# Conditioned convolution, gated feed-forward and attention-weighted expert layers on 32x512 sequences

A Trainium2 kernel in raw Bass, and a series of changes to it. Each change is traced through the code, then its result is given.

The input of 32 samples, 32 channels and 512 positions is handled as eight tiles of 128 rows, in two halves of four tiles. Five engine programs run side by side in one block, and only explicit semaphores order them. PSUM is divided into four accumulator banks `D`, two banks `U` and two banks `M`, and `mm3` forms a product from high and low `F32R` parts. Each half goes through the convolution, the gate, the squared-ReLU `up` chunks, the latent path and the `down` accumulation. Each tile of the second layer is then mixed, scored, combined and added to `X` by `finish`, after which `sync` stores it.

## The inputs

The reference program's inputs, by name, type and shape:

~~~text
x: float32 [32, 32, 512]
cond_128: float32 [32, 128]
fside_S_0: float32 [32]
L0_cond_weight: float32 [32, 8, 9]
L0_cond_c_weight: float32 [32, 128]
L0_ffn_gate_w: float32 [512, 8]
L0_ffn_up_w: float32 [512, 1024]
L0_ffn_down_w: float32 [1024, 512]
L0_ffn_fc1_w: float32 [512, 256]
L0_ffn_fc2_w: float32 [256, 512]
L0_ffn_expert_w: float32 [256, 256]
L0_ffn_ln_gamma: float32 [512]
L0_ffn_ln_beta: float32 [512]
L1_cond_W0: float32 [128, 128]
L1_cond_b0: float32 [128]
L1_cond_W1: float32 [128, 128]
L1_cond_b1: float32 [128]
L1_cond_W2: float32 [128, 8]
L1_cond_b2: float32 [8]
L1_cond_weight: float32 [8, 32, 32, 1]
L1_cond_bias_k: float32 [8, 32]
L1_ffn_W: float32 [512, 512]
L1_ffn_b: float32 [512]
L1_ffn_Wq: float32 [256, 512]
L1_ffn_Wk: float32 [256, 512]
L1_ffn_A: float32 [8, 16, 512]
L1_ffn_Bm: float32 [8, 512, 16]
~~~

## The kernel

This version passes the check below. Parts that the changes do not touch are left out, as marked.

~~~python
import math
from contextlib import ExitStack
import concourse.bass as bass
from concourse import mybir
F32 = mybir.dt.float32
F32R = mybir.dt.float32r
ALU = mybir.AluOpType
ACT = mybir.ActivationFunctionType
AX_X = mybir.AxisListType.X
P = 128
BANK = 512
def bass_adaln_ffn(
    nc: bass.Bass,
    x: bass.AP,
    cond_128: bass.AP,
    fside_S_0: bass.AP,
    L0_cond_weight: bass.AP,
    L0_cond_c_weight: bass.AP,
    L0_ffn_gate_w: bass.AP,
    L0_ffn_up_w: bass.AP,
    L0_ffn_down_w: bass.AP,
    L0_ffn_fc1_w: bass.AP,
# ... lines 23 to 41 left out
):
    N, C, L = x.shape
    CD = cond_128.shape[1]
    INT = L0_ffn_up_w.shape[1]
    LAT = L0_ffn_fc1_w.shape[1]
    NE = L0_ffn_gate_w.shape[1]
    KT = L0_cond_weight.shape[2]
    CG = L0_cond_weight.shape[1]
    KE, CHID = L1_cond_W2.shape[1], L1_cond_W0.shape[1]
    E, R, _ = L1_ffn_A.shape
    DK = L1_ffn_Wq.shape[0] // E
    EPS = 1e-5
    SPT = P // C
    TILES = N // SPT
    HALVES = 2
    TPH = TILES // HALVES
    NPH = N // HALVES
    TOKH = TPH * P
    PH = L // P
    IC = INT // P
    LC = LAT // P
    G = C // CG
    QW = E * DK
    HH = E * R // 2
    EH = E // 2
    QKW = QW + HH
    NWIN = 3
    XW = P + 2
    NR = 3
    SCALE = 1.0 / math.sqrt(DK)
# ... lines 72 to 74 left out
    with ExitStack() as ctx:
        def sb(name, shape, dt=F32, scope=ctx):
            return scope.enter_context(nc.sbuf_tensor(name, shape, dt))
        def sem(name):
            return ctx.enter_context(nc.semaphore(name))
        PS = ctx.enter_context(nc.psum_tensor("PS", [P, 8, BANK], F32))
        D = [PS[:, b, :] for b in range(4)]
        U = [PS[:, 4, :], PS[:, 5, :]]
        M = [PS[:, 6, :], PS[:, 7, :]]
        QK = [(U[0], U[1]), (M[0], M[1])]
# ... lines 85 to 87 left out
        X = sb("X", [P, TILES, L])
        XS = sb("XS", [P, NPH, XW])
# ... lines 90 to 103 left out
        B0 = sb("B0", [P, N * C])
        B1 = sb("B1", [P, N * C])
        BD = sb("BD", [P, TILES, P])
        H_hi = sb("H_hi", [P, PH, TOKH], F32R)
        H_lo = sb("H_lo", [P, PH, TOKH], F32R)
        tf = sb("tf", [P, 2, PH, P])
        sbc = sb("sbc", [P, TOKH])
        top = sb("top", [P, TPH, 8])
        ssum = sb("ssum", [P, TPH])
        ssum_hi = sb("ssum_hi", [P, TPH], F32R)
        ssum_lo = sb("ssum_lo", [P, TPH], F32R)
        st6 = sb("st6", [P, 2, 6])
        mv = sb("mv", [P, TPH, 2])
        ve = sb("ve", [P, TPH])
        nhalf = sb("nhalf", [P, 1])
        rstd = sb("rstd", [P, TPH])
        qk_raw = sb("qk_raw", [P, PH, 2, QW])
        qs = sb("qs", [P, QW])
        pr = sb("pr", [P, QW])
        hw = sb("hw", [P, P])
# ... lines 124 to 127 left out
            def se(name, shape):
                return sb(name, shape, F32, early)
# ... lines 130 to 152 left out
            wk = sb("wk", [KE, C, C], F32, later)
            prod1 = sb("prod1", [KE, N, C], F32, later)
            prod0 = sb("prod0", [CD, N, C], F32, later)
            agg = prod0[0:C]
        ring_last = sb("ring_last", [P, 2, TOKH], F32R)
        R_hi = [ring[:, 0, 0], ring[:, 1, 0], ring_last[:, 0]]
        R_lo = [ring[:, 0, 1], ring[:, 1, 1], ring_last[:, 1]]
        lat_hi = sb("lat_hi", [P, LC, TOKH], F32R)
        lat_lo = sb("lat_lo", [P, LC, TOKH], F32R)
        diag_hi, diag_lo = lat_hi[:, 0], lat_hi[:, 1]
        with ExitStack() as raw:
            up_raw = sb("up_raw", [P, PH, INT], F32, raw)
            dn_raw = sb("dn_raw", [P, IC, L], F32, raw)
            fc_raw = sb("fc_raw", [P, PH, LAT], F32, raw)
            fc2 = sb("fc2", [P, LC, L], F32, raw)
        qkT_hi = sb("qkT_hi", [P, PH, 2, QKW], F32R)
        qkT_lo = sb("qkT_lo", [P, PH, 2, QKW], F32R)
        wT_hi = sb("wT_hi", [P, PH, L], F32R)
        wT_lo = sb("wT_lo", [P, PH, L], F32R)
# ... lines 172 to 253 left out
        s_gate = sem("s_gate")
        s_logit = sem("s_logit")
        s_gT = sem("s_gT")
        s_gTs = sem("s_gTs")
        s_gp = sem("s_gp")
        s_top = sem("s_top")
        s_sum = sem("s_sum")
        s_sumh = sem("s_sumh")
        s_suml = sem("s_suml")
        s_diag = sem("s_diag")
        s_diagl = sem("s_diagl")
        s_sbp = sem("s_sbp")
        s_sb = sem("s_sb")
        s_latp = sem("s_latp")
        s_lats = sem("s_lats")
        s_lath = sem("s_lath")
        s_lat = sem("s_lat")
        s_upp = sem("s_upp")
        s_relu = sem("s_relu")
        s_sq = sem("s_sq")
# ... lines 274 to 306 left out
        NG = 2 * PH + 2
        def wg_src(g):
            if g < PH:
                return qk_raw[:, g]
            if g < 2 * PH:
                return w_raw[:, g - PH]
            return a_raw.rearrange("p c (a q) -> p c a q", a=2) if g == 2 * PH else b_raw
        def wg_dst(g, hi):
            if g < PH:
                return (qkT_hi if hi else qkT_lo)[:, g, :, 0:QW]
            if g < 2 * PH:
                return (wT_hi if hi else wT_lo)[:, g - PH]
            if g == 2 * PH:
                return (qkT_hi if hi else qkT_lo)[:, :, :, QW:QKW]
            return (bT_hi if hi else bT_lo)[:]
        def wg_turned(g):
            flat = fc_raw[:].rearrange("p a b -> p (a b)") if g < G0 else qk_raw[:].rearrange("p c a q -> p (c a q)")
            n = (fc_raw.shape[1] * fc_raw.shape[2] if g < G0 else PH * L) // L
            v = flat[:, g % n * L:(g % n + 1) * L]
            if g < PH:
                return v.rearrange("p (a q) -> p a q", a=2)
            return v.rearrange("p (c a q) -> p c a q", c=PH, a=2) if g == 2 * PH else v
        def groups_after(h, c):
            if h == 0:
                return [c - PH] if c >= PH else []
            return {4: [G0], 5: [G0 + 1, G0 + 2], 6: [G0 + 3, G0 + 4], 7: [G0 + 5]}.get(c, [])
        def conv_bank(T):
            return ((U[0], U[1], D[2], D[3]), (U[0], U[1], M[0], M[1]))[T // TPH][T % TPH]
        def mix_bank(T):
            return (M[T] if T < 2 else D[T % TPH]).rearrange("p (c t) -> p c t", c=PH)
        def bcast_mid(ap, n):
            return ap.unsqueeze(1).broadcast_to([ap.shape[0], n, *ap.shape[1:]])
        def down_done(eng, i):
            h, c = divmod(i, IC)
            if c == IC - 1:
                eng.wait_ge(s_ffn, TPH * (h + 1))
            else:
                eng.wait_ge(s_down, h * (IC - 1) + c + 1)
        XPARTS = [(0, 1), (1, 2), (2, TPH), (TPH, TILES)]
        def phase_copies(eng, t0, t1):
            for s in range(SPT):
                for j in range(PH):
                    if (PH * s + j < 10) == (eng is nc.vector):
                        last = phase_copy(eng, s, j, t0, t1)
            return last
        def phase_copy(eng, s, j, t0, t1):
            src = X[C * s:C * (s + 1), t0:t1, :].rearrange("p t (m j) -> p t m j", j=PH)[:, :, :, j]
            a, b = t0 % TPH, (t1 - 1) % TPH + 1
            dst = XS[C * j:C * (j + 1), a * SPT:b * SPT, 1:1 + P]\
                .rearrange("p (t s) m -> p t s m", s=SPT)[:, :, s]
            if eng is nc.vector:
                return nc.vector.tensor_copy(dst, src)
            return nc.scalar.activation(dst, src, ACT.Copy)
        @block.sync
        def _(sp):
            def load_x(i):
                t0, t1 = XPARTS[i]
                sp.dma_start(X[:, t0:t1, :], xt_dram[:, t0:t1, :]).then_inc(ld_x[i], 16)
            load_x(0)
            sp.dma_start(c_nat[:], cond_128).then_inc(ld_c, 16)
            load_x(1)
            load_x(2)
            sp.dma_start(fsb[:], fside_S_0.partition_broadcast(P)).then_inc(ld_fs, 16)
            sp.dma_start(exraw[:], L0_ffn_expert_w.rearrange("(c p) m -> p c m", p=P)).then_inc(ld_ex, 16)
            for dst, src in ((W0, L1_cond_W0), (W1, L1_cond_W1), (W2, L1_cond_W2), (bk, L1_cond_bias_k)):
                sp.dma_start(dst[:], src).then_inc(ld_cond, 16)
            for dst, src in ((b0, L1_cond_b0), (b1, L1_cond_b1)):
                sp.dma_start(dst[:], src.rearrange("(p a) -> p a", a=1)).then_inc(ld_cond, 16)
            sp.dma_start(b2[:], L1_cond_b2.partition_broadcast(N)).then_inc(ld_cond, 16)
            sp.dma_start(wk[:], L1_cond_weight.rearrange("k o i a -> k o (i a)")).then_inc(ld_cond, 16)
            sp.dma_start(fc2[:], L0_ffn_fc2_w.rearrange("(c p) l -> p c l", p=P)).then_inc(ld_fc2, 16)
            sp.dma_start(gate[:], L0_ffn_gate_w.rearrange("(m p) e -> m p e", p=PH)).then_inc(ld_gate, 16)
            upv = L0_ffn_up_w.rearrange("(m p) i -> m p i", p=PH)
            sp.dma_start(up_raw[:, :, 0:INT // 2], upv[:, :, 0:INT // 2]).then_inc(ld_up[0], 16)
            sp.dma_start(fc_raw[:], L0_ffn_fc1_w.rearrange("(m p) i -> m p i", p=PH)).then_inc(ld_fc, 16)
            sp.dma_start(up_raw[:, :, INT // 2:INT], upv[:, :, INT // 2:INT]).then_inc(ld_up[1], 16)
            dnv = L0_ffn_down_w.rearrange("(c p) l -> p c l", p=P)
            for i in range(2):
                cs = slice(i * IC // 2, (i + 1) * IC // 2)
                sp.dma_start(dn_raw[:, cs, :], dnv[:, cs, :]).then_inc(ld_dn[i], 16)
            load_x(3)
            sp.dma_start(gamma[:], L0_ffn_ln_gamma.partition_broadcast(P)).then_inc(ld_gb, 16)
            sp.dma_start(rowb[:], L0_ffn_ln_beta.partition_broadcast(P)).then_inc(ld_gb, 16)
            def load_blocks(dst, w, sem_):
                wv = w.rearrange("(j c) (p a r) -> a p c j r", c=C, p=PH, r=C)
                for a in range(PH):
                    for p in range(PH):
                        sp.dma_start(dst[C * a:C * (a + 1), p].rearrange("c (j r) -> c j r", r=C), wv[a, p])\
                            .then_inc(sem_, 16)
            for i, w in enumerate((L1_ffn_Wq, L1_ffn_Wk)):
                load_blocks(qk_raw[:, :, i], w, ld_qk)
            sp.wait_ge(s_conv, TILES)
            load_blocks(w_raw, L1_ffn_W, ld_w)
            sp.wait_ge(s_H, TILES)
            load_blocks(a_raw, L1_ffn_A.rearrange("e r l -> (e r) l"), ld_ab)
            epb = C // R
            for a in range(PH):
                for e in range(epb):
                    bv = L1_ffn_Bm[a * epb + e].rearrange("(j c) r -> c j r", c=C)
                    sp.dma_start(b_raw[C * a:C * (a + 1)].rearrange("c (j e r) -> c j e r", e=epb, r=R)[:, :, e], bv)\
                        .then_inc(ld_ab, 16)
            sp.wait_ge(s_xb, TILES)
            sp.dma_start(rowb[:], L1_ffn_b.partition_broadcast(P)).then_inc(ld_b, 16)
            for T in range(TILES):
                sp.wait_ge(s_fin, T + 1)
                sp.dma_start(out_dram[:, T, :], X[:, T, :]).then_inc(s_out, 16)
            sp.wait_ge(s_out, 16 * TILES)
        @block.gpsimd
        def _(pool):
            nc.gpsimd.memset(ident[:], 0.0).then_inc(s_ident, 1)
            nc.gpsimd.memset(wc_pad[:], 0.0).then_inc(s_zero, 1)
            pool.wait_ge(s_ident, 1)
            nc.gpsimd.affine_select(out=ident[:], in_=ident[:], compare_op=ALU.not_equal, fill=1.0, base=0,
                                    pattern=[[-1, P]], channel_multiplier=1).then_inc(s_ident, 1)
            nc.gpsimd.memset(gmask[:], 1.0).then_inc(s_gmask, 1)
            pool.wait_ge(s_gmask, 1)
            nc.gpsimd.affine_select(out=gmask[:], in_=gmask[:], compare_op=ALU.is_ge, fill=0.0, base=0,
                                    pattern=[[-CG, G]], channel_multiplier=1).then_inc(s_gmask, 1)
            pool.wait_ge(s_gmask, 2)
            nc.gpsimd.affine_select(out=gmask[:], in_=gmask[:], compare_op=ALU.is_ge, fill=0.0, base=CG - 1,
                                    pattern=[[CG, G]], channel_multiplier=-1).then_inc(s_gmask, 1)
            nc.gpsimd.memset(XS[:, :, 0:1], 0.0)
            nc.gpsimd.memset(XS[:, :, XW - 1:XW], 0.0).then_inc(s_zero, 1)
            pool.wait_ge(s_cT, 1)
            nc.gpsimd.tensor_tensor(prod0[:], bcast_mid(cwT[:], N), cT[:].unsqueeze(2).broadcast_to([CD, N, C]),
                                    ALU.mult).then_inc(s_prod0, 1)
            nc.gpsimd.memset(nhalf[:], -0.5)
            nc.gpsimd.memset(gate_hl[:].bitcast(mybir.dt.uint32), 0).then_inc(s_gatez, 1)
            nc.gpsimd.memset(BD[:], 0.0).then_inc(s_zero, 1)
            pool.wait_ge(s_fc2h, 1)
            nc.gpsimd.tensor_tensor(fc2_lo, fc2[:], fc2_hi.bitcast(F32), ALU.subtract).then_inc(s_fc2, 1)
            pool.wait_ge(s_fch, 1)
            nc.gpsimd.tensor_tensor(fc_lo[:], fc_raw[:], fc_hi[:].bitcast(F32), ALU.subtract).then_inc(s_fc, 1)
            def split_dn(c):
                pool.wait_ge(s_dnh, c + 1)
                nc.gpsimd.tensor_tensor(dn_lo[:, c, :], dn_raw[:, c, :], dn_hi[:, c, :].bitcast(F32),
                                        ALU.subtract).then_inc(s_dn, 1)
            split_dn(0)
            pool.wait_ge(s_zero, 3)
            pool.wait_ge(s_agg, 2)
            pool.wait_ge(s_dn, 1)
            for s in range(SPT):
                if s:
                    pool.wait_ge(s_BD, s)
                nc.gpsimd.tensor_copy(BD[C * s:C * (s + 1), :, C * s:C * (s + 1)],
                                      agg.rearrange("p o (t s) -> p s t o", s=SPT)[:, s]).then_inc(s_BD, 1)
            pool.wait_ge(s_BD, SPT)
            def add_beta(T):
                if T == 0:
                    pool.wait_ge(ld_gb, 32)
                if T % TPH == 0:
                    pool.wait_ge(xs_v, 3 + T // TPH)
                    pool.wait_ge(xs_a, 3 + T // TPH)
                nc.gpsimd.tensor_tensor(X[:, T, :], X[:, T, :], rowb[:], ALU.add).then_inc(s_xb, 1)
            def norm_scale(T):
                t = T % TPH
                pool.wait_ge(s_mv, T + 1)
                if T >= TPH:
                    pool.wait_ge(s_x1, T - TPH + 1)
                nc.gpsimd.tensor_scalar(ve[:, t:t + 1], mv[:, t, 1:2], EPS, 1.0, ALU.add, ALU.mult)\
                    .then_inc(s_ve, 1)
                pool.wait_ge(s_ve, T + 1)
                nc.gpsimd.tensor_tensor(rstd[:, t:t + 1], ve[:, t:t + 1], nhalf[:], ALU.pow).then_inc(s_rstd, 1)
            def add_bias(h):
                for t in range(TPH):
                    T = h * TPH + t
                    pool.wait_ge(s_yp, T + 1)
                    nc.gpsimd.tensor_tensor(X[:, T, :], X[:, T, :], rowb[:], ALU.add).then_inc(s_x1b, 1)
            def group_split(g):
                pool.wait_ge(s_wgh, g + 1)
                nc.gpsimd.tensor_tensor(wg_dst(g, False), wg_turned(g), wg_dst(g, True).bitcast(F32), ALU.subtract)\
                    .then_inc(s_wg, 1)
# ... lines 479 to 496 left out
        def _(act):
            act.dma_start(wc_nat[:], L0_cond_weight).then_inc(ld_wc, 16)
            act.dma_start(cw_nat[:], L0_cond_c_weight).then_inc(ld_c, 16)
            act.wait_ge(s_ones, 1)
            nc.scalar.activation(ones_r[:], ones[:], ACT.Copy).then_inc(s_ones, 1)
            def shift_copies(i):
                act.wait_ge(ld_x[i], 16)
                phase_copies(nc.scalar, *XPARTS[i]).then_inc(xs_a, 1)
            def split_up(c):
                act.wait_ge(ld_up[c // (IC // 2)], 16)
                nc.scalar.activation(up_hi[:, c], up_raw[:, :, c * P:(c + 1) * P], ACT.Copy).then_inc(s_uph, 1)
            def split_dn(c):
                act.wait_ge(ld_dn[c // (IC // 2)], 16)
                nc.scalar.activation(dn_hi[:, c, :], dn_raw[:, c, :], ACT.Copy).then_inc(s_dnh, 1)
            def split_H(T):
                t = T % TPH
                act.wait_ge(s_tf, T + 1)
                nc.scalar.activation(H_hi[:, :, t * P:(t + 1) * P], tf[:, T % 2], ACT.Copy).then_inc(s_Hh, 1)
            def up_relu(i):
                act.wait_ge(s_upp, i + 1)
                if i:
                    act.wait_ge(s_sq, i)
                nc.scalar.activation(relu[:], U[i % 2], ACT.Relu).then_inc(s_relu, 1)
            def up_split(i):
                act.wait_ge(s_sq, i + 1)
                if i >= NR:
                    down_done(act, i - NR)
                nc.scalar.activation(R_hi[i % NR], U[i % 2], ACT.Copy).then_inc(s_Rh, 1)
            def scale_rows(h):
                act.wait_ge(s_sbp, h + 1)
                nc.scalar.activation(sbc[:], M[0], ACT.Copy).then_inc(s_sb, 1)
            def diag_low(h):
                act.wait_ge(s_suml, h + 1)
                for t in range(TPH):
                    last = nc.scalar.activation(diag_lo[:, t * P:(t + 1) * P], ident[:], ACT.Copy,
                                                scale=ssum_lo[:, t:t + 1].bitcast(F32))
                last.then_inc(s_diagl, 1)
            def gate_copy(h):
                act.wait_ge(s_gT, h + 1)
                if h:
                    act.wait_ge(s_lats, LC)
                nc.scalar.activation(sbc[0:2 * NE, :], M[0][0:2 * NE, :], ACT.Copy).then_inc(s_gTs, 1)
            def lat_split(n):
                act.wait_ge(s_lats, n + 1)
                if n == 0:
                    act.wait_ge(s_BD, SPT)
                nc.scalar.activation(lat_hi[:, n % LC], M[(n + 1) % LC], ACT.Copy).then_inc(s_lath, 1)
            def group_split(g):
                act.wait_ge(s_wgt, g + 1)
                nc.scalar.activation(wg_dst(g, True), wg_turned(g), ACT.Copy).then_inc(s_wgh, 1)
            for i in range(3):
                shift_copies(i)
            act.wait_ge(s_prod0, 1)
            nc.scalar.activation(prod0_hi, prod0[:].rearrange("d n o -> d (n o)"), ACT.Copy).then_inc(s_prod0h, 1)
            act.wait_ge(s_exTp, 1)
            nc.scalar.activation(exT_hi.rearrange("p c m -> p (c m)"), M[1], ACT.Copy).then_inc(s_exTh, 1)
            act.wait_ge(ld_fc2, 16)
            nc.scalar.activation(fc2_hi, fc2[:], ACT.Copy).then_inc(s_fc2h, 1)
            act.wait_ge(ld_cond, 16 * 8)
            act.wait_ge(s_c1p, 1)
# ... lines 557 to 573 left out
            act.wait_ge(s_gatez, 1)
            nc.scalar.activation(gate_hl[:, :, 0:NE], gate[:], ACT.Copy).then_inc(s_gateh, 1)
            act.wait_ge(ld_fc, 16)
            nc.scalar.activation(fc_hi[:], fc_raw[:], ACT.Copy).then_inc(s_fch, 1)
            split_up(2)
            split_up(3)
            split_up(4)
            act.wait_ge(s_prod1, 1)
            nc.scalar.activation(prod1_hi, prod1[:].rearrange("k n o -> k (n o)"), ACT.Copy).then_inc(s_prod1h, 1)
            def make_B1():
                for i in range(2):
                    act.wait_ge(s_B1p, i + 1)
                    nc.scalar.activation(B1[:, i * BANK:(i + 1) * BANK], D[2 + i], ACT.Copy).then_inc(s_B1, 1)
            for h in range(HALVES):
                i0 = h * IC
# ... lines 589 to 592 left out
                if h == 0:
                    gate_copy(h)
                    up_split(i0)
                else:
                    up_split(i0)
                    gate_copy(h)
                up_relu(i0 + 1)
                if h == 0:
                    split_dn(0)
                diag_low(h)
                if h == 0:
                    make_B1()
                scale_rows(h)
                up_split(i0 + 1)
                if h == 0:
                    split_up(5)
                up_relu(i0 + 2)
                up_split(i0 + 2)
                for n in range(LC):
                    if h == 0:
                        split_dn(1 + n)
                        split_up(6 + n)
                    lat_split(h * LC + n)
# ... lines 616 to 625 left out
            def y_split(T):
                t = T % TPH
                act.wait_ge(s_yb, T + 1)
                nc.scalar.activation(H_hi[:, :, t * P:(t + 1) * P],
                                     mix_bank(T), ACT.Copy).then_inc(s_Yh, 1)
            def q_copy(T):
                act.wait_ge(s_qkp, T + 1)
                if T:
                    act.wait_ge(s_pr, T)
                nc.scalar.activation(qs[:], QK[T % 2][0][:, 0:QW], ACT.Copy).then_inc(s_q, 1)
            def exp_scores(T):
                act.wait_ge(s_nmx, T + 1)
                nc.scalar.activation(sm[:, T % 2, 2, :], sm[:, T % 2, 0, :], ACT.Exp, scale=SCALE,
                                     bias=sm[:, T % 2, 1, 1:2], accum_out=sm[:, T % 2, 3, 0:1]).then_inc(s_e, 1)
            def hw_split(T):
                act.wait_ge(s_hwp, T + 1)
                if T >= 2:
                    act.wait_ge(s_res, T - 1)
                nc.scalar.activation(hwT_hi[:, T % 2], QK[T % 2][0][:, 0:P], ACT.Copy).then_inc(s_hwh, 1)
            y_split(0)
            y_split(1)
# ... lines 647 to 657 left out
                y_split(T + 3)
            _, b, c, d = range(TILES - 4, TILES)
            hw_split(b)
            q_copy(c)
            exp_scores(c)
            q_copy(d)
            exp_scores(d)
            hw_split(c)
            hw_split(d)
        @block.vector
        def _(dve):
            def shift_copies(i):
                dve.wait_ge(ld_x[i], 16)
                phase_copies(nc.vector, *XPARTS[i]).then_inc(xs_v, 1)
            def split_up(c):
                dve.wait_ge(s_uph, c + 1)
                nc.vector.tensor_tensor(up_lo[:, c], up_raw[:, :, c * P:(c + 1) * P], up_hi[:, c].bitcast(F32),
                                        ALU.subtract).then_inc(s_up, 1)
            def add_ctx(T):
                dve.wait_ge(s_conv, T + 1)
                if T == 0:
                    dve.wait_ge(s_B0, 2)
                if T >= 2:
                    dve.wait_ge(s_H, T - 1)
                nc.vector.tensor_tensor(
                    tf[:, T % 2].rearrange("m p (n o) -> m n p o", o=C),
                    conv_bank(T).rearrange("m (n p o) -> m n p o", n=SPT, p=PH),
                    B0[:, T * P:(T + 1) * P].rearrange("m (n o) -> m n o", o=C).unsqueeze(2)
                    .broadcast_to([P, SPT, PH, C]), ALU.add).then_inc(s_tf, 1)
            def split_H(T):
                t = T % TPH
                dve.wait_ge(s_Hh, T + 1)
                hs = slice(t * P, (t + 1) * P)
                nc.vector.tensor_tensor(H_lo[:, :, hs], tf[:, T % 2], H_hi[:, :, hs].bitcast(F32),
                                        ALU.subtract).then_inc(s_H, 1)
            def gate_sum(h):
                dve.wait_ge(s_gp, h + 1)
                parts = M[1][:, 0:TPH * 2 * NE].rearrange("p (t v e) -> p t e v", t=TPH, v=2)
                nc.vector.reduce_sum(logit[:], parts, AX_X).then_inc(s_logit, 1)
                dve.wait_ge(s_logit, h + 1)
                for t in range(TPH):
                    last = nc.vector.max(top[:, t], logit[:, t])
                last.then_inc(s_top, 1)
                dve.wait_ge(s_top, h + 1)
                nc.vector.tensor_tensor(ssum[:].unsqueeze(2), top[:, :, 0:1], top[:, :, 1:2], ALU.add)\
                    .then_inc(s_sum, 1)
                dve.wait_ge(s_sum, h + 1)
                nc.vector.tensor_copy(ssum_hi[:], ssum[:]).then_inc(s_sumh, 1)
                dve.wait_ge(s_sumh, h + 1)
                nc.vector.tensor_tensor(ssum_lo[:], ssum[:], ssum_hi[:].bitcast(F32), ALU.subtract).then_inc(s_suml, 1)
                for t in range(TPH):
                    last = nc.vector.tensor_scalar(diag_hi[:, t * P:(t + 1) * P], ident[:],
                                                   ssum_hi[:, t:t + 1].bitcast(F32), None, ALU.mult)
                last.then_inc(s_diag, 1)
            def up_square(i):
                dve.wait_ge(s_relu, i + 1)
                nc.vector.tensor_tensor(U[i % 2], U[i % 2], relu[:], ALU.mult).then_inc(s_sq, 1)
            def up_split(i):
                dve.wait_ge(s_Rh, i + 1)
                nc.vector.tensor_tensor(R_lo[i % NR], U[i % 2], R_hi[i % NR].bitcast(F32),
                                        ALU.subtract).then_inc(s_R, 1)
            def lat_scale(n):
                dve.wait_ge(s_latp, n + 1)
                dve.wait_ge(s_sb, n // LC + 1)
                b = M[(n + 1) % LC]
                nc.vector.tensor_tensor(b, b, sbc[:], ALU.mult).then_inc(s_lats, 1)
            def lat_split(n):
                dve.wait_ge(s_lath, n + 1)
                nc.vector.tensor_tensor(lat_lo[:, n % LC], M[(n + 1) % LC], lat_hi[:, n % LC].bitcast(F32),
                                        ALU.subtract).then_inc(s_lat, 1)
            def turn_group(g):
                if g == 0:
# ... lines 730 to 754 left out
            def norm_apply(T):
                dve.wait_ge(s_rstd, T + 1)
                dve.wait_ge(s_cen, T + 1)
                dve.wait_ge(s_xb, T + 1)
                nc.vector.scalar_tensor_tensor(X[:, T, :], D[T % TPH], rstd[:, T % TPH:T % TPH + 1], X[:, T, :],
                                               ALU.mult, ALU.add).then_inc(s_x1, 1)
# ... lines 761 to 822 left out
            def split_prod1():
                dve.wait_ge(s_prod1h, 1)
                nc.vector.tensor_tensor(prod1_lo, prod1[:].rearrange("k n o -> k (n o)"), prod1_hi.bitcast(F32),
                                        ALU.subtract).then_inc(s_prod1s, 1)
            def turn_agg():
                dve.wait_ge(s_AGp, 1)
                for b in range(2):
                    nc.vector.transpose(agg[:, b * (C // 2):(b + 1) * (C // 2), :].rearrange("i o n -> i (o n)"),
                                        D[b][0:C, :]).then_inc(s_agg, 1)
            for h in range(HALVES):
# ... lines 833 to 847 left out
                up_square(i0)
                if h == 0:
                    split_prod1()
                up_split(i0)
                gate_sum(h)
                if h == 0:
                    turn_agg()
                up_square(i0 + 1)
                up_split(i0 + 1)
                if h == 0:
                    split_up(5)
                up_square(i0 + 2)
                up_split(i0 + 2)
                for n in range(LC):
                    if h == 0:
                        split_up(6 + n)
                    lat_scale(h * LC + n)
                    lat_split(h * LC + n)
                for c in range(3, IC):
# ... lines 867 to 872 left out
            def y_bias(T):
                dve.wait_ge(s_yp, T + 1)
                b = mix_bank(T)
                nc.vector.tensor_tensor(b, b, bcast_mid(B1[:, T * P:(T + 1) * P], PH), ALU.add).then_inc(s_yb, 1)
            def y_split(T):
                hs = slice(T % TPH * P, (T % TPH + 1) * P)
                dve.wait_ge(s_Yh, T + 1)
                nc.vector.tensor_tensor(H_lo[:, :, hs], mix_bank(T), H_hi[:, :, hs].bitcast(F32),
                                        ALU.subtract).then_inc(s_Y, 1)
            def scores(T):
                s = sm[:, T % 2]
                dve.wait_ge(s_q, T + 1)
                nc.vector.tensor_tensor(pr[:], QK[T % 2][1][:, 0:QW], qs[:], ALU.mult).then_inc(s_pr, 1)
                dve.wait_ge(s_pr, T + 1)
                nc.vector.reduce_sum(s[:, 0, :], pr[:].rearrange("p (e d) -> p e d", e=E), AX_X).then_inc(s_sc, 1)
                dve.wait_ge(s_sc, T + 1)
                nc.vector.reduce_max(s[:, 1, 0:1], s[:, 0, :], AX_X).then_inc(s_mx, 1)
                dve.wait_ge(s_mx, T + 1)
                nc.vector.tensor_scalar(s[:, 1, 1:2], s[:, 1, 0:1], -SCALE, None, ALU.mult).then_inc(s_nmx, 1)
            def weigh(T):
                s = sm[:, T % 2]
                dve.wait_ge(s_e, T + 1)
                nc.vector.reciprocal(s[:, 3, 1:2], s[:, 3, 0:1]).then_inc(s_rc, 1)
                dve.wait_ge(s_rc, T + 1)
                if T:
                    dve.wait_ge(s_hwp, T)
                for a in range(2):
                    last = nc.vector.scalar_tensor_tensor(
                        hw[:, a * HH:(a + 1) * HH].rearrange("p (e r) -> p e r", e=EH),
                        QK[T % 2][a][:, QW:QKW].rearrange("p (e r) -> p e r", e=EH), s[:, 3, 1:2],
                        s[:, 2, a * EH:(a + 1) * EH].unsqueeze(2).broadcast_to([P, EH, R]), ALU.mult, ALU.mult)
                last.then_inc(s_hw, 1)
            def hw_split(T):
                dve.wait_ge(s_hwh, T + 1)
                nc.vector.tensor_tensor(hwT_lo[:, T % 2], QK[T % 2][0][:, 0:P], hwT_hi[:, T % 2].bitcast(F32),
                                        ALU.subtract).then_inc(s_hwT, 1)
            def finish(T):
                dve.wait_ge(s_res, T + 1)
                dve.wait_ge(s_x1b, T + 1)
                nc.vector.tensor_tensor(X[:, T, :], D[T % TPH], X[:, T, :], ALU.add).then_inc(s_fin, 1)
            y_bias(0)
            y_split(0)
            y_bias(1)
            norm_stats(TPH)
            y_split(1)
            norm_stats(TPH + 1)
            norm_apply(TPH)
            norm_stats(TPH + 2)
            norm_apply(TPH + 1)
            norm_stats(TPH + 3)
# ... lines 923 to 942 left out
            a, b, c, d = range(TILES - 4, TILES)
            hw_split(b)
            finish(a)
            scores(c)
            weigh(c)
            scores(d)
            hw_split(c)
            weigh(d)
            finish(b)
            hw_split(d)
            finish(c)
            finish(d)
        @block.tensor
        def _(pe):
            def mm3(o, lh, ll, rh, rl, start, stop):
                nc.tensor.matmul(o, lh, rh, start=start, stop=False)
                nc.tensor.matmul(o, lh, rl, start=False, stop=False)
                return nc.tensor.matmul(o, ll, rh, start=False, stop=stop)
            def conv(T):
                if T == TPH:
                    pe.wait_ge(s_R, IC)
# ... lines 964 to 971 left out
            def gate_rows(h):
                if h == 0:
                    pe.wait_ge(s_gate, 1)
                    pe.wait_ge(s_aT, 1)
                else:
                    pe.wait_ge(s_tf, TPH + 3)
                for p in range(PH):
                    nc.tensor.matmul(M[0], gate_hl[:, p], H_hi[:, p], start=(p == 0), stop=False)
                    last = nc.tensor.matmul(M[0], gate_hl[:, p], H_lo[:, p], start=False, stop=(p == PH - 1))
                last.then_inc(s_gT, 1)
            def gate_logits(h):
                pe.wait_ge(s_gTs, h + 1)
                if h == 0:
                    pe.wait_ge(s_exT, 1)
                else:
                    pe.wait_ge(s_tf, TILES)
                for t in range(TPH):
                    last = nc.tensor.transpose(M[1][:, t * 2 * NE:(t + 1) * 2 * NE],
                                               sbc[0:2 * NE, t * P:(t + 1) * P], ident[0:2 * NE, 0:2 * NE])
                last.then_inc(s_gp, 1)
            def up(i, part=None):
                h, c = divmod(i, IC)
                if h == 0:
                    pe.wait_ge(s_up, c + 1)
                if part is None:
                    part = slice(0, TOKH)
                if c < 2:
                    pe.wait_ge(s_H, TPH * h + part.stop // P)
                    pe.wait_ge(s_tf, TPH * h + c + 1)
                if i >= 2:
                    pe.wait_ge(s_R, i - 1)
                for p in range(PH):
                    last = mm3(U[i % 2][:, part], up_hi[:, c, p], up_lo[:, c, p], H_hi[:, p, part],
                               H_lo[:, p, part], p == 0, p == PH - 1)
                if part.stop == TOKH:
                    last.then_inc(s_upp, 1)
            def scale_rows(h):
                pe.wait_ge(s_diag, h + 1)
                pe.wait_ge(s_diagl, h + 1)
                nc.tensor.matmul(M[0], ones_r[:], diag_hi, start=True, stop=False)
                nc.tensor.matmul(M[0], ones_r[:], diag_lo, start=False, stop=True).then_inc(s_sbp, 1)
            def latent(n):
                h, c = divmod(n, LC)
                if c == 0:
                    pe.wait_ge(s_top, h + 1)
                else:
                    pe.wait_ge(s_sb, h + 1)
                if h == 0:
                    pe.wait_ge(s_fc, 1)
                for p in range(PH):
                    last = mm3(M[(n + 1) % LC], fc_hi[:, p, c * P:(c + 1) * P], fc_lo[:, p, c * P:(c + 1) * P],
                               H_hi[:, p], H_lo[:, p], p == 0, p == PH - 1)
                last.then_inc(s_latp, 1)
            def down(i):
# ... lines 1026 to 1043 left out
            def routed(h):
                pe.wait_ge(s_lat, LC * (h + 1))
                for t in range(TPH):
                    ts = slice(t * P, (t + 1) * P)
                    for c in range(LC):
                        mm3(D[t], lat_hi[:, c, ts], lat_lo[:, c, ts], ex_hi[:, c], ex_lo[:, c], False, False)
# ... lines 1050 to 1063 left out
            def qk(T):
# ... lines 1065 to 1068 left out
                if T >= 2:
                    pe.wait_ge(s_hwT, T - 1)
                for a in range(2):
                    for p in range(PH):
                        last = mm3(QK[T % 2][a][:, 0:QKW], H_hi[:, p, ts], H_lo[:, p, ts],
                                   qkT_hi[:, p, a], qkT_lo[:, p, a], p == 0, p == PH - 1)
                last.then_inc(s_qkp, 1)
            def dense(T):
                ts = slice(T % TPH * P, (T % TPH + 1) * P)
                if T < 2:
                    pe.wait_ge(s_x1, TPH + T + 1)
                for p in range(PH):
                    mm3(D[T % TPH], H_hi[:, p, ts], H_lo[:, p, ts], wT_hi[:, p], wT_lo[:, p], p == 0, False)
            def turn_hw(T):
                pe.wait_ge(s_hw, T + 1)
                nc.tensor.transpose(QK[T % 2][0][:, 0:P], hw[:], ident[:]).then_inc(s_hwp, 1)
            def combine(T):
                pe.wait_ge(s_hwT, T + 1)
                mm3(D[T % TPH], hwT_hi[:, T % 2], hwT_lo[:, T % 2], bT_hi[:], bT_lo[:], False, True)\
                    .then_inc(s_res, 1)
            def turn_expert():
                pe.wait_ge(ld_ex, 16)
                for mc in range(LC):
                    for lc in range(LC):
                        last = nc.tensor.transpose(M[1][:, mc * LAT + lc * P:mc * LAT + (lc + 1) * P],
                                                   exraw[:, lc, mc * P:(mc + 1) * P], ident[:])
                last.then_inc(s_exTp, 1)
            pe.wait_ge(s_ident, 2)
            pe.wait_ge(s_wcp, 1)
            for a in range(NWIN):
# ... lines 1099 to 1105 left out
            nc.tensor.transpose(M[0][:, 0:N], c_nat[:], ident[0:N, 0:N])
            nc.tensor.transpose(M[0][:, N:N + C], cw_nat[:], ident[0:C, 0:C]).then_inc(s_cTp, 1)
            pe.wait_ge(s_wconv, 1)
            pe.wait_ge(s_zero, 2)
# ... lines 1110 to 1141 left out
            def turn_att():
                pe.wait_ge(s_att, 5)
                nc.tensor.transpose(M[0][0:KE, 0:N], att[:, 0, :], ident[0:N, 0:N]).then_inc(s_aTp, 1)
            def mixing():
                pe.wait_ge(s_aT, 1)
                pe.wait_ge(s_E2, LC)
                wf = wk[:].rearrange("k o i -> k (o i)")
                for b in range(2):
                    last = nc.tensor.matmul(D[b][0:N, :], attT[:], wf[:, b * BANK:(b + 1) * BANK],
                                            start=True, stop=True)
                last.then_inc(s_AGp, 1)
            def mixing_bias():
                pe.wait_ge(s_prod1s, 1)
                pe.wait_ge(s_tf, TPH)
                for i in range(2):
                    bs = slice(i * BANK, (i + 1) * BANK)
                    nc.tensor.matmul(D[2 + i], ones_r[0:KE, :], prod1_hi[:, bs], start=True, stop=False)
                    nc.tensor.matmul(D[2 + i], ones_r[0:KE, :], prod1_lo[:, bs], start=False, stop=True)\
                        .then_inc(s_B1p, 1)
            for h in range(HALVES):
# ... lines 1162 to 1169 left out
                    turn_att()
                up(h * IC, slice(TOKH // 2, TOKH))
                if h == 0:
                    mixing()
                gate_rows(h)
                up(h * IC + 1, slice(TOKH // 2, TOKH))
                gate_logits(h)
                if h == 0:
                    mixing_bias()
                up(h * IC + 2)
                scale_rows(h)
                for n in range(LC):
                    latent(h * LC + n)
                for c in range(IC):
                    down(h * IC + c)
                    if c == 1:
                        routed(h)
                    if c + 3 < IC:
                        up(h * IC + c + 3)
# ... lines 1189 to 1204 left out
                mix(T + 3)
            a, b, c, d = range(TILES - 4, TILES)
            qk(c)
            turn_hw(b)
            combine(a)
            qk(d)
            dense(c)
            turn_hw(c)
            combine(b)
            dense(d)
            turn_hw(d)
            combine(c)
            combine(d)
_INS = ['x', 'cond_128', 'fside_S_0', 'L0_cond_weight', 'L0_cond_c_weight', 'L0_ffn_gate_w', 'L0_ffn_up_w',
        'L0_ffn_down_w', 'L0_ffn_fc1_w', 'L0_ffn_fc2_w', 'L0_ffn_expert_w', 'L0_ffn_ln_gamma', 'L0_ffn_ln_beta',
        'L1_cond_W0', 'L1_cond_b0', 'L1_cond_W1', 'L1_cond_b1', 'L1_cond_W2', 'L1_cond_b2', 'L1_cond_weight',
        'L1_cond_bias_k', 'L1_ffn_W', 'L1_ffn_b', 'L1_ffn_Wq', 'L1_ffn_Wk', 'L1_ffn_A', 'L1_ffn_Bm']
_OUTS = [((32, 32, 512), 'float32')]
def kernel(**inputs):
    import numpy as _np
    import concourse.bacc as _bacc
    from concourse import mybir as _mybir
# ... lines 1227 to 1229 left out
    for name in _INS:
        a = _np.ascontiguousarray(inputs[name])
        arrays[f"in_{name}_dram"] = a
        args.append(nc.dram_tensor(f"in_{name}_dram", a.shape, _mybir.dt.from_np(a.dtype), kind="ExternalInput").ap())
    for i, (shape, dtype) in enumerate(_OUTS):
        dt = _mybir.dt.from_np(_np.dtype(dtype))
        args.append(nc.dram_tensor(f"out_{i}_dram", shape, dt, kind="ExternalOutput").ap())
# ... lines 1237 to 1241 left out
~~~

## The check

Each version is built for the chip and then run in the instruction-level simulator with its race detector on. The run must end, and the outputs must be finite and agree with the reference within bounds. A version can fail by a data race (a PSUM bank conflict among them), a semaphore race, a deadlock, NaN or inf, wrong values, a read of memory that it has not written, or a refusal by the build. The simulator fills memory that was never written with NaN and refuses most reads of bytes that still belong to an earlier tile.

## Change 1, to the kernel above

~~~diff
--- before.py
+++ after.py
@@ -334,6 +334,8 @@
             return ((U[0], U[1], D[2], D[3]), (U[0], U[1], M[0], M[1]))[T // TPH][T % TPH]
         def mix_bank(T):
             return (M[T] if T < 2 else D[T % TPH]).rearrange("p (c t) -> p c t", c=PH)
+        def last_half(i):
+            return (D[(TILES - 1) % TPH], D[0])[i][:, i * L // 2:(i + 1) * L // 2]
         def bcast_mid(ap, n):
             return ap.unsqueeze(1).broadcast_to([ap.shape[0], n, *ap.shape[1:]])
         def down_done(eng, i):
@@ -409,8 +411,9 @@
             sp.dma_start(rowb[:], L1_ffn_b.partition_broadcast(P)).then_inc(ld_b, 16)
             for T in range(TILES):
                 sp.wait_ge(s_fin, T + 1)
-                sp.dma_start(out_dram[:, T, :], X[:, T, :]).then_inc(s_out, 16)
-            sp.wait_ge(s_out, 16 * TILES)
+                ls = slice(0, L if T < TILES - 1 else L // 2)
+                sp.dma_start(out_dram[:, T, ls], X[:, T, ls]).then_inc(s_out, 16)
+            sp.wait_ge(s_out, 16 * (TILES + 1))
         @block.gpsimd
         def _(pool):
             nc.gpsimd.memset(ident[:], 0.0).then_inc(s_ident, 1)
@@ -664,6 +667,8 @@
             exp_scores(d)
             hw_split(c)
             hw_split(d)
+            act.wait_ge(s_fin, TILES + 1)
+            act.dma_start(out_dram[:, d, L // 2:L], X[:, d, L // 2:L]).then_inc(s_out, 16)
         @block.vector
         def _(dve):
             def shift_copies(i):
@@ -910,6 +915,12 @@
                 dve.wait_ge(s_res, T + 1)
                 dve.wait_ge(s_x1b, T + 1)
                 nc.vector.tensor_tensor(X[:, T, :], D[T % TPH], X[:, T, :], ALU.add).then_inc(s_fin, 1)
+            def finish_halves(T):
+                dve.wait_ge(s_x1b, T + 1)
+                for i in range(2):
+                    dve.wait_ge(s_res, T + 1 + i)
+                    ls = slice(i * L // 2, (i + 1) * L // 2)
+                    nc.vector.tensor_tensor(X[:, T, ls], last_half(i), X[:, T, ls], ALU.add).then_inc(s_fin, 1)
             y_bias(0)
             y_split(0)
             y_bias(1)
@@ -949,9 +960,9 @@
             hw_split(c)
             weigh(d)
             finish(b)
+            finish(c)
             hw_split(d)
-            finish(c)
-            finish(d)
+            finish_halves(d)
         @block.tensor
         def _(pe):
             def mm3(o, lh, ll, rh, rl, start, stop):
@@ -1085,6 +1096,18 @@
             def combine(T):
                 pe.wait_ge(s_hwT, T + 1)
                 mm3(D[T % TPH], hwT_hi[:, T % 2], hwT_lo[:, T % 2], bT_hi[:], bT_lo[:], False, True)\
+                    .then_inc(s_res, 1)
+            def dense_half(T, i):
+                ts = slice(T % TPH * P, (T % TPH + 1) * P)
+                ls = slice(i * L // 2, (i + 1) * L // 2)
+                if i:
+                    pe.wait_ge(s_fin, TILES - TPH + 1)
+                for p in range(PH):
+                    mm3(last_half(i), H_hi[:, p, ts], H_lo[:, p, ts], wT_hi[:, p, ls], wT_lo[:, p, ls], p == 0, False)
+            def combine_half(T, i):
+                ls = slice(i * L // 2, (i + 1) * L // 2)
+                pe.wait_ge(s_hwT, T + 1)
+                mm3(last_half(i), hwT_hi[:, T % 2], hwT_lo[:, T % 2], bT_hi[:, ls], bT_lo[:, ls], False, True)\
                     .then_inc(s_res, 1)
             def turn_expert():
                 pe.wait_ge(ld_ex, 16)
@@ -1211,10 +1234,12 @@
             dense(c)
             turn_hw(c)
             combine(b)
-            dense(d)
+            dense_half(d, 0)
+            combine(c)
             turn_hw(d)
-            combine(c)
-            combine(d)
+            dense_half(d, 1)
+            combine_half(d, 0)
+            combine_half(d, 1)
 _INS = ['x', 'cond_128', 'fside_S_0', 'L0_cond_weight', 'L0_cond_c_weight', 'L0_ffn_gate_w', 'L0_ffn_up_w',
         'L0_ffn_down_w', 'L0_ffn_fc1_w', 'L0_ffn_fc2_w', 'L0_ffn_expert_w', 'L0_ffn_ln_gamma', 'L0_ffn_ln_beta',
         'L1_cond_W0', 'L1_cond_b0', 'L1_cond_W1', 'L1_cond_b1', 'L1_cond_W2', 'L1_cond_b2', 'L1_cond_weight',
~~~

The change computes the last tile in two column halves, in `D[(TILES - 1) % TPH]` and `D[0]`, stores them with two DMAs, and reorders the tail. Two things are to be checked: whether `D[0]` has been read by its earlier `finish` before `dense_half(d, 1)` opens a group there, and whether the waits on `s_res`, `s_fin` and `s_out` match the increments that the new order produces.

`last_half(1)` is `D[0][:, 256:512]`. Tile 4 uses `D[0]` before it: `combine(a)` completes the sum, and `finish(a)` with `a` = 4 reads it. `sync` stores tile `T` on `sp.wait_ge(s_fin, T + 1)`, so that `finish` is the fifth increment. `dense_half(d, 1)` waits for `TILES - TPH + 1` = 5, so its `p == 0` matmul opens a group in a bank already read. Half 0 accumulates in `D[3]`; between its dense and combine parts come `combine(c)` in `D[2]`, `turn_hw(d)` in `M[0]` and `D[0]`, all other banks.

`combine` takes `s_res` to 7 at tile 6, and the two `combine_half` calls make 8 and 9. `finish(c)` waits for 7, and `finish_halves(d)` waits for 8, then 9. `combine(c)` needs `s_hwT` at 7 from `hw_split(c)`, which the vector engine issues before `finish(c)`; `combine_half` needs 8 from `hw_split(d)`, issued before `finish_halves(d)`.

`s_fin` thus reaches 9: `sync` stores columns 0 to 255 at 8, and the scalar engine stores the rest at 9. Nine stores give `s_out` 144, which is `16 * (TILES + 1)`.

Verdict: it passes the check.

Result: the version passed the check.

## Change 2, to the kernel above

This one passes the check and is taken as given; later changes start from it.

~~~diff
--- before.py
+++ after.py
@@ -989,7 +989,7 @@
                     last = nc.tensor.transpose(M[1][:, t * 2 * NE:(t + 1) * 2 * NE],
                                                sbc[0:2 * NE, t * P:(t + 1) * P], ident[0:2 * NE, 0:2 * NE])
                 last.then_inc(s_gp, 1)
-            def up(i, part=None):
+            def up(i, part=None, ps=range(PH)):
                 h, c = divmod(i, IC)
                 if h == 0:
                     pe.wait_ge(s_up, c + 1)
~~~

## Change 3, on top of change 2

~~~diff
--- before.py
+++ after.py
@@ -110,8 +110,9 @@
         sbc = sb("sbc", [P, TOKH])
         top = sb("top", [P, TPH, 8])
         ssum = sb("ssum", [P, TPH])
-        ssum_hi = sb("ssum_hi", [P, TPH], F32R)
-        ssum_lo = sb("ssum_lo", [P, TPH], F32R)
+        ssum_r = sb("ssum_r", [P, TPH], F32R)
+        ssum_hl = sb("ssum_hl", [P, 2, TPH])
+        blocks = sb("blocks", [2 * TPH, TPH])
         st6 = sb("st6", [P, 2, 6])
         mv = sb("mv", [P, TPH, 2])
         ve = sb("ve", [P, TPH])
@@ -159,7 +160,7 @@
         R_lo = [ring[:, 0, 1], ring[:, 1, 1], ring_last[:, 1]]
         lat_hi = sb("lat_hi", [P, LC, TOKH], F32R)
         lat_lo = sb("lat_lo", [P, LC, TOKH], F32R)
-        diag_hi, diag_lo = lat_hi[:, 0], lat_hi[:, 1]
+        srows = lat_hi[0:2 * TPH, 0].rearrange("k (t q) -> k t q", t=TPH)
         with ExitStack() as raw:
             up_raw = sb("up_raw", [P, PH, INT], F32, raw)
             dn_raw = sb("dn_raw", [P, IC, L], F32, raw)
@@ -260,8 +261,9 @@
         s_sum = sem("s_sum")
         s_sumh = sem("s_sumh")
         s_suml = sem("s_suml")
-        s_diag = sem("s_diag")
-        s_diagl = sem("s_diagl")
+        s_sumT = sem("s_sumT")
+        s_srows = sem("s_srows")
+        s_blocks = sem("s_blocks")
         s_sbp = sem("s_sbp")
         s_sb = sem("s_sb")
         s_latp = sem("s_latp")
@@ -431,6 +433,11 @@
             nc.gpsimd.tensor_tensor(prod0[:], bcast_mid(cwT[:], N), cT[:].unsqueeze(2).broadcast_to([CD, N, C]),
                                     ALU.mult).then_inc(s_prod0, 1)
             nc.gpsimd.memset(nhalf[:], -0.5)
+            nc.gpsimd.memset(blocks[:], 0.0).then_inc(s_blocks, 1)
+            for i in range(2):
+                pool.wait_ge(s_blocks, i + 1)
+                nc.gpsimd.affine_select(out=blocks[:], in_=blocks[:], compare_op=ALU.not_equal, fill=1.0,
+                                        base=-i * TPH, pattern=[[-1, TPH]], channel_multiplier=1).then_inc(s_blocks, 1)
             nc.gpsimd.memset(gate_hl[:].bitcast(mybir.dt.uint32), 0).then_inc(s_gatez, 1)
             nc.gpsimd.memset(BD[:], 0.0).then_inc(s_zero, 1)
             pool.wait_ge(s_fc2h, 1)
@@ -525,12 +532,6 @@
             def scale_rows(h):
                 act.wait_ge(s_sbp, h + 1)
                 nc.scalar.activation(sbc[:], M[0], ACT.Copy).then_inc(s_sb, 1)
-            def diag_low(h):
-                act.wait_ge(s_suml, h + 1)
-                for t in range(TPH):
-                    last = nc.scalar.activation(diag_lo[:, t * P:(t + 1) * P], ident[:], ACT.Copy,
-                                                scale=ssum_lo[:, t:t + 1].bitcast(F32))
-                last.then_inc(s_diagl, 1)
             def gate_copy(h):
                 act.wait_ge(s_gT, h + 1)
                 if h:
@@ -599,7 +600,6 @@
                 up_relu(i0 + 1)
                 if h == 0:
                     split_dn(0)
-                diag_low(h)
                 if h == 0:
                     make_B1()
                 scale_rows(h)
@@ -702,13 +702,16 @@
                 nc.vector.tensor_tensor(ssum[:].unsqueeze(2), top[:, :, 0:1], top[:, :, 1:2], ALU.add)\
                     .then_inc(s_sum, 1)
                 dve.wait_ge(s_sum, h + 1)
-                nc.vector.tensor_copy(ssum_hi[:], ssum[:]).then_inc(s_sumh, 1)
+                nc.vector.tensor_copy(ssum_r[:], ssum[:]).then_inc(s_sumh, 1)
                 dve.wait_ge(s_sumh, h + 1)
-                nc.vector.tensor_tensor(ssum_lo[:], ssum[:], ssum_hi[:].bitcast(F32), ALU.subtract).then_inc(s_suml, 1)
-                for t in range(TPH):
-                    last = nc.vector.tensor_scalar(diag_hi[:, t * P:(t + 1) * P], ident[:],
-                                                   ssum_hi[:, t:t + 1].bitcast(F32), None, ALU.mult)
-                last.then_inc(s_diag, 1)
+                nc.vector.tensor_copy(ssum_hl[:, 0], ssum_r[:].bitcast(F32))
+                nc.vector.tensor_tensor(ssum_hl[:, 1], ssum[:], ssum_r[:].bitcast(F32), ALU.subtract).then_inc(s_suml, 1)
+            def spread_sums(h):
+                dve.wait_ge(s_sumT, h + 1)
+                dve.wait_ge(s_blocks, 3)
+                nc.vector.tensor_tensor(srows, bcast_mid(M[1][0:2 * TPH, 256:256 + P], TPH),
+                                        blocks[:].unsqueeze(2).broadcast_to([2 * TPH, TPH, P]), ALU.mult)\
+                    .then_inc(s_srows, 1)
             def up_square(i):
                 dve.wait_ge(s_relu, i + 1)
                 nc.vector.tensor_tensor(U[i % 2], U[i % 2], relu[:], ALU.mult).then_inc(s_sq, 1)
@@ -854,6 +857,7 @@
                     turn_agg()
                 up_square(i0 + 1)
                 up_split(i0 + 1)
+                spread_sums(h)
                 if h == 0:
                     split_up(5)
                 up_square(i0 + 2)
@@ -1000,20 +1004,23 @@
                     pe.wait_ge(s_tf, TPH * h + c + 1)
                 if i >= 2:
                     pe.wait_ge(s_R, i - 1)
-                for p in range(PH):
+                for p in ps:
                     last = mm3(U[i % 2][:, part], up_hi[:, c, p], up_lo[:, c, p], H_hi[:, p, part],
                                H_lo[:, p, part], p == 0, p == PH - 1)
-                if part.stop == TOKH:
+                if part.stop == TOKH and p == PH - 1:
                     last.then_inc(s_upp, 1)
             def scale_rows(h):
-                pe.wait_ge(s_diag, h + 1)
-                pe.wait_ge(s_diagl, h + 1)
-                nc.tensor.matmul(M[0], ones_r[:], diag_hi, start=True, stop=False)
-                nc.tensor.matmul(M[0], ones_r[:], diag_lo, start=False, stop=True).then_inc(s_sbp, 1)
+                pe.wait_ge(s_srows, h + 1)
+                nc.tensor.matmul(M[0], ones_r[0:2 * TPH, :], lat_hi[0:2 * TPH, 0], start=True, stop=True)\
+                    .then_inc(s_sbp, 1)
+            def turn_sums(h):
+                pe.wait_ge(s_suml, h + 1)
+                nc.tensor.transpose(M[1][0:2 * TPH, 256:256 + P], ssum_hl[:].rearrange("p v t -> p (v t)"), ident[:])\
+                    .then_inc(s_sumT, 1)
             def latent(n):
                 h, c = divmod(n, LC)
                 if c == 0:
-                    pe.wait_ge(s_top, h + 1)
+                    pe.wait_ge(s_srows, h + 1)
                 else:
                     pe.wait_ge(s_sb, h + 1)
                 if h == 0:
@@ -1176,7 +1183,9 @@
                 gate_logits(h)
                 if h == 0:
                     mixing_bias()
-                up(h * IC + 2)
+                up(h * IC + 2, ps=range(0, 2))
+                turn_sums(h)
+                up(h * IC + 2, ps=range(2, PH))
                 scale_rows(h)
                 for n in range(LC):
                     latent(h * LC + n)
~~~

The change replaces the diagonal matrices behind `scale_rows` with a transpose of the sums, which `spread_sums` masks with `blocks` into rows of `lat_hi`, and splits `up(h * IC + 2)` around `turn_sums`. Two things are to be checked: whether `M[1]` and `lat_hi` are free when `turn_sums` and `spread_sums` write them, and whether the engines' orders of `up_split(i0 + 1)`, `spread_sums` and `scale_rows` contain no circular wait.

`turn_sums(h)` waits `pe.wait_ge(s_suml, h + 1)`. In `gate_sum` that increment follows, through `s_logit`, `s_top`, `s_sum` and `s_sumh`, the `reduce_sum` that reads `M[1]`, so the gate parts are consumed before columns 256 to 383 are written. `spread_sums` writes `lat_hi[0:8, 0]`; the version it starts from wrote all of `lat_hi[:, 0]` earlier in the vector engine's order. In the second half, `turn_sums(1)` follows `routed(0)` on the tensor engine, whose matmuls complete in program order. Both buffers are free.

For `h = 0` the vector engine runs `up_split(i0 + 1)` and then `spread_sums(h)`. That `up_split` waits for `s_Rh` at 2, and the scalar engine's `up_split(0)` has given 1. The second increment belongs to the scalar engine's `up_split(i0 + 1)`, issued after its `scale_rows(0)`, which waits for `s_sbp` at 1. The tensor engine's `scale_rows(0)` supplies it, but first waits for `s_srows` at 1, which is 0 until `spread_sums(0)` runs. Vector waits for scalar, scalar for tensor, tensor for vector: the first half deadlocks.

Verdict: it deadlocks.

Result: the version deadlocked.

~~~text
DeadlockException: Deadlock detected!
simulate(): machine quiescent with 14 timeline(s) still parked — deadlock:
  Core 0: PE waits for DVE, DVE waits for ACT, ACT waits for PE.
  Core 0: PE is stuck at I-1400 (Matmult, kernel.py:1014): s_srows (Sem187) is 0 and must be >= 1. DVE I-766 (TensorTensor, kernel.py:712) would add 1, but comes 2 instructions after I-763, where DVE is stuck; 1 more instruction would add to it.
  Core 0: DVE is stuck at I-763 (TensorTensor, kernel.py:720): s_Rh (Sem198) is 1 and must be >= 2. ACT I-404 (Activation, kernel.py:531) would add 1, but comes 1 
~~~

## Change 4, on top of change 2

~~~diff
--- before.py
+++ after.py
@@ -110,8 +110,9 @@
         sbc = sb("sbc", [P, TOKH])
         top = sb("top", [P, TPH, 8])
         ssum = sb("ssum", [P, TPH])
-        ssum_hi = sb("ssum_hi", [P, TPH], F32R)
-        ssum_lo = sb("ssum_lo", [P, TPH], F32R)
+        ssum_r = sb("ssum_r", [P, TPH], F32R)
+        ssum_hl = sb("ssum_hl", [P, 2, TPH])
+        blocks = sb("blocks", [2 * TPH, TPH])
         st6 = sb("st6", [P, 2, 6])
         mv = sb("mv", [P, TPH, 2])
         ve = sb("ve", [P, TPH])
@@ -159,7 +160,7 @@
         R_lo = [ring[:, 0, 1], ring[:, 1, 1], ring_last[:, 1]]
         lat_hi = sb("lat_hi", [P, LC, TOKH], F32R)
         lat_lo = sb("lat_lo", [P, LC, TOKH], F32R)
-        diag_hi, diag_lo = lat_hi[:, 0], lat_hi[:, 1]
+        srows = lat_hi[0:2 * TPH, 0].rearrange("k (t q) -> k t q", t=TPH)
         with ExitStack() as raw:
             up_raw = sb("up_raw", [P, PH, INT], F32, raw)
             dn_raw = sb("dn_raw", [P, IC, L], F32, raw)
@@ -260,8 +261,9 @@
         s_sum = sem("s_sum")
         s_sumh = sem("s_sumh")
         s_suml = sem("s_suml")
-        s_diag = sem("s_diag")
-        s_diagl = sem("s_diagl")
+        s_sumT = sem("s_sumT")
+        s_srows = sem("s_srows")
+        s_blocks = sem("s_blocks")
         s_sbp = sem("s_sbp")
         s_sb = sem("s_sb")
         s_latp = sem("s_latp")
@@ -431,6 +433,11 @@
             nc.gpsimd.tensor_tensor(prod0[:], bcast_mid(cwT[:], N), cT[:].unsqueeze(2).broadcast_to([CD, N, C]),
                                     ALU.mult).then_inc(s_prod0, 1)
             nc.gpsimd.memset(nhalf[:], -0.5)
+            nc.gpsimd.memset(blocks[:], 0.0).then_inc(s_blocks, 1)
+            for i in range(2):
+                pool.wait_ge(s_blocks, i + 1)
+                nc.gpsimd.affine_select(out=blocks[:], in_=blocks[:], compare_op=ALU.not_equal, fill=1.0,
+                                        base=-i * TPH, pattern=[[-1, TPH]], channel_multiplier=1).then_inc(s_blocks, 1)
             nc.gpsimd.memset(gate_hl[:].bitcast(mybir.dt.uint32), 0).then_inc(s_gatez, 1)
             nc.gpsimd.memset(BD[:], 0.0).then_inc(s_zero, 1)
             pool.wait_ge(s_fc2h, 1)
@@ -525,12 +532,6 @@
             def scale_rows(h):
                 act.wait_ge(s_sbp, h + 1)
                 nc.scalar.activation(sbc[:], M[0], ACT.Copy).then_inc(s_sb, 1)
-            def diag_low(h):
-                act.wait_ge(s_suml, h + 1)
-                for t in range(TPH):
-                    last = nc.scalar.activation(diag_lo[:, t * P:(t + 1) * P], ident[:], ACT.Copy,
-                                                scale=ssum_lo[:, t:t + 1].bitcast(F32))
-                last.then_inc(s_diagl, 1)
             def gate_copy(h):
                 act.wait_ge(s_gT, h + 1)
                 if h:
@@ -599,11 +600,10 @@
                 up_relu(i0 + 1)
                 if h == 0:
                     split_dn(0)
-                diag_low(h)
                 if h == 0:
                     make_B1()
+                up_split(i0 + 1)
                 scale_rows(h)
-                up_split(i0 + 1)
                 if h == 0:
                     split_up(5)
                 up_relu(i0 + 2)
@@ -702,13 +702,16 @@
                 nc.vector.tensor_tensor(ssum[:].unsqueeze(2), top[:, :, 0:1], top[:, :, 1:2], ALU.add)\
                     .then_inc(s_sum, 1)
                 dve.wait_ge(s_sum, h + 1)
-                nc.vector.tensor_copy(ssum_hi[:], ssum[:]).then_inc(s_sumh, 1)
+                nc.vector.tensor_copy(ssum_r[:], ssum[:]).then_inc(s_sumh, 1)
                 dve.wait_ge(s_sumh, h + 1)
-                nc.vector.tensor_tensor(ssum_lo[:], ssum[:], ssum_hi[:].bitcast(F32), ALU.subtract).then_inc(s_suml, 1)
-                for t in range(TPH):
-                    last = nc.vector.tensor_scalar(diag_hi[:, t * P:(t + 1) * P], ident[:],
-                                                   ssum_hi[:, t:t + 1].bitcast(F32), None, ALU.mult)
-                last.then_inc(s_diag, 1)
+                nc.vector.tensor_copy(ssum_hl[:, 0], ssum_r[:].bitcast(F32))
+                nc.vector.tensor_tensor(ssum_hl[:, 1], ssum[:], ssum_r[:].bitcast(F32), ALU.subtract).then_inc(s_suml, 1)
+            def spread_sums(h):
+                dve.wait_ge(s_sumT, h + 1)
+                dve.wait_ge(s_blocks, 3)
+                nc.vector.tensor_tensor(srows, bcast_mid(M[1][0:2 * TPH, 256:256 + P], TPH),
+                                        blocks[:].unsqueeze(2).broadcast_to([2 * TPH, TPH, P]), ALU.mult)\
+                    .then_inc(s_srows, 1)
             def up_square(i):
                 dve.wait_ge(s_relu, i + 1)
                 nc.vector.tensor_tensor(U[i % 2], U[i % 2], relu[:], ALU.mult).then_inc(s_sq, 1)
@@ -854,6 +857,7 @@
                     turn_agg()
                 up_square(i0 + 1)
                 up_split(i0 + 1)
+                spread_sums(h)
                 if h == 0:
                     split_up(5)
                 up_square(i0 + 2)
@@ -1000,20 +1004,23 @@
                     pe.wait_ge(s_tf, TPH * h + c + 1)
                 if i >= 2:
                     pe.wait_ge(s_R, i - 1)
-                for p in range(PH):
+                for p in ps:
                     last = mm3(U[i % 2][:, part], up_hi[:, c, p], up_lo[:, c, p], H_hi[:, p, part],
                                H_lo[:, p, part], p == 0, p == PH - 1)
-                if part.stop == TOKH:
+                if part.stop == TOKH and p == PH - 1:
                     last.then_inc(s_upp, 1)
             def scale_rows(h):
-                pe.wait_ge(s_diag, h + 1)
-                pe.wait_ge(s_diagl, h + 1)
-                nc.tensor.matmul(M[0], ones_r[:], diag_hi, start=True, stop=False)
-                nc.tensor.matmul(M[0], ones_r[:], diag_lo, start=False, stop=True).then_inc(s_sbp, 1)
+                pe.wait_ge(s_srows, h + 1)
+                nc.tensor.matmul(M[0], ones_r[0:2 * TPH, :], lat_hi[0:2 * TPH, 0], start=True, stop=True)\
+                    .then_inc(s_sbp, 1)
+            def turn_sums(h):
+                pe.wait_ge(s_suml, h + 1)
+                nc.tensor.transpose(M[1][0:2 * TPH, 256:256 + P], ssum_hl[:].rearrange("p v t -> p (v t)"), ident[:])\
+                    .then_inc(s_sumT, 1)
             def latent(n):
                 h, c = divmod(n, LC)
                 if c == 0:
-                    pe.wait_ge(s_top, h + 1)
+                    pe.wait_ge(s_srows, h + 1)
                 else:
                     pe.wait_ge(s_sb, h + 1)
                 if h == 0:
@@ -1176,7 +1183,9 @@
                 gate_logits(h)
                 if h == 0:
                     mixing_bias()
-                up(h * IC + 2)
+                up(h * IC + 2, ps=range(0, 2))
+                turn_sums(h)
+                up(h * IC + 2, ps=range(2, PH))
                 scale_rows(h)
                 for n in range(LC):
                     latent(h * LC + n)
~~~

The change builds the `scale_rows` operand from transposed sums that `spread_sums` masks with `blocks`, splits `up(h * IC + 2)` around `turn_sums`, and puts the scalar engine's `up_split(i0 + 1)` before its `scale_rows`. Two things are to be checked: whether the waits linking `up_split(i0 + 1)`, `spread_sums` and `scale_rows` form no cycle, and whether `M[1]` and `lat_hi` hold no live data when `turn_sums` and `spread_sums` write them.

For `h = 0` the scalar engine's `up_split(i0 + 1)` follows `make_B1()`, fed by `mixing_bias()`, which the tensor engine issues before the split `up`. It needs `s_sq` at 2 from `up_square(1)`, and brings `s_Rh` to 2. That releases the vector engine's `up_split(1)`, then `spread_sums`, whose `s_sumT` comes from `turn_sums` after `gate_sum`'s `s_suml`. `s_srows` releases the tensor engine's `scale_rows`, and `s_sbp` the scalar engine's. For `h = 1` the added `down_done` concerns first-half chunks, issued earlier. No link returns.

`s_suml` follows the `reduce_sum` of `M[1]`, and `latent` with `c == 0` reuses that bank only after `s_srows`. The split `up` keeps its group in bank 4 or 5, away from bank 7, and increments `s_upp` once, at `p == PH - 1`. `lat_hi[:, 0]` was written earlier in the vector order by the version it starts from; `turn_sums(1)` follows `routed(0)`, and matmuls complete in program order. `lat_split` overwrites the rows behind `s_sb`. `blocks` is 1 at rows `t` and `t + 4`, so the ones matmul adds high and low sums.

Verdict: it passes the check.

Result: the version passed the check.
